# A change to a kernel

A Trainium2 kernel in Tile for eight cores. Each change is traced through the code before it is run; then its result is given, and at the end why.

## The inputs

From the reference program:

~~~python
kernel_name = 'mk_sandwich_d1_jaxref_r4_a0256f'
_drawn_inputs = setup_float32
def setup_float32(seed: int=0):
    np.random.seed(seed)
    _w = jnp.asarray
    def _L0_attn_setup():
        import jax, jax.numpy as jnp
        import numpy as np
        B, T, HID = (16, 128, 256)
        NH, NKV, D = (8, 4, 128)
        THETA = 10000.0
        def _rotate_half(x):
            x1, x2 = (x[..., :x.shape[-1] // 2], x[..., x.shape[-1] // 2:])
            return jnp.concatenate((-x2, x1), axis=-1)
        key = jax.random.key(0)
        k0, k1, k2, k3, k4 = jax.random.split(key, 5)
        s = 0.02
        return {'hidden_states': jax.random.normal(k0, (B, T, HID), dtype=jnp.float32), 'Wq': s * jax.random.normal(k1, (HID, NH * D), dtype=jnp.float32), 'Wk': s * jax.random.normal(k2, (HID, NKV * D), dtype=jnp.float32), 'Wv': s * jax.random.normal(k3, (HID, NKV * D), dtype=jnp.float32), 'Wo': s * jax.random.normal(k4, (NH * D, HID), dtype=jnp.float32)}
    _L0_attn_in = _L0_attn_setup()
    def _L0_ffn_setup():
        import jax, jax.numpy as jnp
        import numpy as np
        N_EXPERTS = 8
        TOP_K = 2
        D_MODEL = 256
        HIDDEN = 1024
        ROUTED_H = 256
        BATCH, SEQ = (2, 1024)
        key = jax.random.key(0)
        ks = jax.random.split(key, 8)
        std = 0.02
        return {'x': jax.random.normal(ks[0], (BATCH, SEQ, D_MODEL), dtype=jnp.float32), 'w12': std * jax.random.normal(ks[1], (N_EXPERTS, 2 * ROUTED_H, D_MODEL), dtype=jnp.float32), 'w3': std * jax.random.normal(ks[2], (N_EXPERTS, D_MODEL, ROUTED_H), dtype=jnp.float32), 'shared_w1': std * jax.random.normal(ks[3], (HIDDEN, D_MODEL), dtype=jnp.float32), 'shared_w2': std * jax.random.normal(ks[4], (HIDDEN, D_MODEL), dtype=jnp.float32), 'shared_w3': std * jax.random.normal(ks[5], (D_MODEL, HIDDEN), dtype=jnp.float32), 'router_w': std * jax.random.normal(ks[6], (N_EXPERTS, D_MODEL), dtype=jnp.float32), 'expert_bias': jnp.zeros((N_EXPERTS,), dtype=jnp.float32)}
    _L0_ffn_in = _L0_ffn_setup()
    _d = {'L0_attn_hidden_states': _L0_attn_in['hidden_states'], 'L0_attn_Wq': _L0_attn_in['Wq'], 'L0_attn_Wk': _L0_attn_in['Wk'], 'L0_attn_Wv': _L0_attn_in['Wv'], 'L0_attn_Wo': _L0_attn_in['Wo'], 'L0_ffn_w12': _L0_ffn_in['w12'], 'L0_ffn_w3': _L0_ffn_in['w3'], 'L0_ffn_shared_w1': _L0_ffn_in['shared_w1'], 'L0_ffn_shared_w2': _L0_ffn_in['shared_w2'], 'L0_ffn_shared_w3': _L0_ffn_in['shared_w3'], 'L0_ffn_router_w': _L0_ffn_in['router_w'], 'L0_ffn_expert_bias': _L0_ffn_in['expert_bias']}
    _x0 = _d['L0_attn_hidden_states']
    _d['L0_attn_hidden_states'] = jax.random.normal(jax.random.fold_in(jax.random.key(0), 1), (16, 512, 256), dtype=_x0.dtype)
    del _x0
    return _d
def setup_float32(seed=0):
    import zlib
    import numpy as np
    out = dict(_drawn_inputs(seed))
    spreads = {'L0_ffn_expert_bias': (0.0, 0.1)}
    factors = {}
    for name, (base, spread) in spreads.items():
        noise = np.random.default_rng([zlib.crc32(name.encode()), seed]).standard_normal(out[name].shape)
        drawn = base * np.exp(spread * noise) if base else spread * noise
        out[name] = jnp.asarray(drawn.astype(out[name].dtype))
    for name, factor in factors.items():
        out[name] = (out[name] * factor).astype(out[name].dtype)
    return out
def setup_inputs():
    return {k: jnp.asarray(v).astype(jnp.bfloat16) for k, v in setup_float32(0).items()}
~~~

## The kernel

This version passes the check below. Parts that the changes do not touch are left out, as marked.

~~~python
from contextlib import ExitStack
import numpy as np
import ml_dtypes
import concourse.bass as bass
from concourse import mybir
from concourse.libnrt import PhysicalAddress, logical_to_physical_core_id
from concourse.replica_groups import get_dma_mask_from_physical
BF = mybir.dt.bfloat16
F = mybir.dt.float32
I32 = mybir.dt.int32
U32 = mybir.dt.uint32
ALU = mybir.AluOpType
ACT = mybir.ActivationFunctionType
ET = mybir.EngineType
AX = mybir.AxisListType
EPS = 1e-5
NH, NKV, T, HID, E = 8, 4, 512, 256, 8
SCALE = 1.0 / float(np.sqrt(128.0))
NT = 15
BAD_AT = 8191.5
def input_shard_spec():
    return {"L0_attn_hidden_states": (("core_a", "core_b", "hbm"), None, None)}
def bf16(a):
    return np.ascontiguousarray(a).astype(ml_dtypes.bfloat16)
def rope_tables():
    d = np.arange(64, dtype=np.float64) * 2.0 / 128.0
    inv = 1.0 / 10000.0**d
    ang = np.outer(inv, np.arange(T, dtype=np.float64))
    cos, sin = np.cos(ang), np.sin(ang)
    return np.stack([bf16(np.concatenate([cos, cos], 0)), bf16(np.concatenate([-sin, sin], 0))], 1)
def small_consts():
    return np.concatenate([bf16(np.eye(128)), bf16(np.triu(np.ones((128, 128)), 1)), bf16(np.ones((128, 128)))], 1)
def route_consts():
    row = np.concatenate([np.arange(8.0), np.arange(4) * 128.0, np.tril(np.ones((8, 8)), -1).ravel(), np.arange(15.0), [0.0]])
    return np.tile(row.astype(np.float32), (128, 1))
def kernel(tc, ins, outs):
# ... lines 37 to 42 left out
    XS = [nc.dram_tensor(f"xslots{b}", [NT * 128, 256], BF) for b in range(2)]
    YS = [nc.dram_tensor(f"yslots{b}", [NT * 128, 256], BF) for b in range(2)]
    es = ExitStack()
    with es:
        W = es.enter_context(tc.sbuf_pool(name="w", bufs=1))
        A = es.enter_context(tc.sbuf_pool(name="act", bufs=1))
        P = es.enter_context(tc.psum_pool(name="ps", bufs=1))
        att = ExitStack()
        Q = att.enter_context(tc.sbuf_pool(name="att", bufs=2))
        M = es.enter_context(tc.sbuf_pool(name="tmp", bufs=2, side="right"))
        def big(dt=F, n=1024):
            return P.tile([128, n], dt, name="big", tag="big", bufs=2)
        def sm(dt=F, n=512):
            return P.tile([128, n], dt, name="sm", tag="sm", bufs=4)
        es.enter_context(tc.manual_schedule(engines={ET.SP, ET.PE, ET.Pool, ET.DVE, ET.Activation}))
        xs = A.tile([128, 8, 256], BF, name="xs")
        xv = x.rearrange("(n p) d -> p n d", p=128)
        cst = W.tile([128, 384], BF, name="cst")
        wq = Q.tile([128, 2, 1024], BF, name="wq", bufs=1)
        wk = Q.tile([128, 2, 512], BF, name="wk", bufs=1)
        wv = Q.tile([128, 2, 512], BF, name="wv", bufs=1)
        cs = Q.tile([128, 2, T], BF, name="cs", bufs=1)
        wo = W.tile([128, 8, 256], BF, name="wo")
        rw = W.tile([8, 256], BF, name="rw")
        rc = W.tile([128, 92], F, name="rc")
        biasb = W.tile([128, 8], BF, name="biasb")
# ... lines 69 to 80 left out
        w1T = W.tile([128, 2, 1024], BF, name="w1T")
        w2T = W.tile([128, 2, 1024], BF, name="w2T")
        w3T = W.tile([128, 8, 256], BF, name="w3T")
        rT = W.tile([128, 2, 16], BF, name="rT")
        weT = W.tile([128, 8, 1536], BF, name="weT")
        neghalf = W.tile([128, 8], F, name="neghalf")
        epst = W.tile([128, 8], F, name="epst")
        zero = W.tile([128, 256], BF, name="zero")
        warm = W.tile([128, 1], F, name="warm")
# ... lines 90 to 92 left out
        nc.scalar.activation(out=warm[:], in_=epst[:, 0:1], func=ACT.Sqrt)
        pw = sm()
        for _ in range(18):
            nc.tensor.matmul(pw[:, 0:256], lhsT=zero[:, 0:128], rhs=zero[:], start=True, stop=True)
        vsb = Q.tile([128, 8, 4, 130], BF, name="vsb", bufs=1)
        nc.gpsimd.memset(vsb[:, :, :, 128:129], 1.0)
        def load_early():
            nc.sync.dma_start(out=wo[:], in_=ins["L0_attn_Wo"][:, :].rearrange("(k p) n -> p k n", p=128))
            nc.sync.dma_start_transpose(out=w1T[:], in_=ins["L0_ffn_shared_w1"][:, :])
            nc.sync.dma_start_transpose(out=w2T[:], in_=ins["L0_ffn_shared_w2"][:, :])
        def load_late():
            nc.sync.dma_start(out=rc[:], in_=rc_d[:, :])
            nc.sync.dma_start(out=biasb[:], in_=ins["L0_ffn_expert_bias"][:].rearrange("(o e) -> o e", o=1).broadcast_to([128, 8]))
            for b in range(2):
                nc.sync.dma_start(out=XS[b][:, :].rearrange("(n p) d -> p n d", p=128), in_=zero[:, None, :].broadcast_to([128, NT, 256]))
            nc.sync.dma_start_transpose(out=w3T[:], in_=ins["L0_ffn_shared_w3"][:, :])
            for e in range(8):
                nc.sync.dma_start_transpose(out=weT[:, e, 0:1024].rearrange("p (k h) -> p k h", k=2), in_=ins["L0_ffn_w12"][e, :, :])
                nc.sync.dma_start_transpose(out=weT[:, e, 1024:1536].rearrange("p (k h) -> p k h", k=2), in_=ins["L0_ffn_w3"][e, :, :])
        def rstd_into(r, var_ap, n):
            ve = M.tile([128, n], F, name="ve", tag=f"ve{n}", bufs=4)
            nc.gpsimd.tensor_tensor(out=ve[:], in0=var_ap, in1=epst[:, 0:n], op=ALU.add)
            nc.gpsimd.tensor_tensor(out=r[:], in0=ve[:], in1=neghalf[:, 0:n], op=ALU.pow)
        def rstd_of(var_ap, n, tag):
            r = A.tile([128, n], F, name="rs" + tag)
            rstd_into(r, var_ap, n)
            return r
        def stats_later(src, mv_out):
            st = M.tile([128, 6], F, name="st", bufs=6)
            nc.vector.bn_stats(out=st[:], in_=src)
            yield
            nc.vector.bn_aggr(out=mv_out, in_=st[:])
        def stats(src, mv_out):
            for _ in stats_later(src, mv_out):
                pass
        xT = Q.tile([128, 2, 1024], BF, name="xT", bufs=1)
        qk = Q.tile([128, 8, 3, T], BF, name="qk", bufs=1)
        def ln_in(b):
            mv = A.tile([128, 4, 2], F, name=f"mv1_{b}")
            xh = Q.tile([128, 4, 256], BF, name="xh")
            rs = M.tile([128, 4], F, name="rs1")
            for n in range(4):
                stats(xs[:, 4 * b + n, :], mv[:, n, :])
            nc.scalar.activation(out=rs[:], in_=mv[:, :, 1], func=ACT.Sqrt, bias=epst[:, 0:1])
            nc.vector.reciprocal(out=rs[:], in_=rs[:])
            for n in range(4):
                nc.vector.tensor_scalar(out=xh[:, n, :], in0=xs[:, 4 * b + n, :], scalar1=mv[:, n, 0:1], scalar2=rs[:, n : n + 1], op0=ALU.subtract, op1=ALU.mult)
            return xh
        def ln_turn(b, xh, hh):
            pt = sm(BF, 1024)
            for n in (2 * hh, 2 * hh + 1):
                for k in range(2):
                    o = k * 256 + (n - 2 * hh) * 128
                    nc.tensor.transpose(pt[:, o : o + 128], xh[:, n, k * 128 : (k + 1) * 128], ident)
            c0 = b * 512 + hh * 256
            nc.scalar.copy(out=xT[:, :, c0 : c0 + 256], in_=pt[:, 0:512].rearrange("p (k t) -> p k t", k=2))
        turning = []
        def turn_step():
            if turning:
                turning.pop(0)()
        def qk_chunk(b, c, pool_t2):
            p = big()
            for i in range(2):
                h = 2 * c + i
# ... lines 157 to 160 left out
            raw = Q.tile([128, 2, T], BF, name="raw", bufs=4)
            swp = Q.tile([128, 2, T], BF, name="swp", bufs=11)
            nc.scalar.copy(out=raw[:], in_=p[:].rearrange("p (i t) -> p i t", i=2))
            nc.sync.dma_start(out=swp[0:64], in_=raw[64:128])
            nc.sync.dma_start(out=swp[64:128], in_=raw[0:64])
# ... lines 166 to 168 left out
            def second():
                eng = nc.gpsimd if pool_t2 else nc.vector
                eng.tensor_tensor(out=swp[:], in0=swp[:], in1=sb, op=ALU.mult)
            def both():
                nc.vector.tensor_tensor(out=dst, in0=dst, in1=swp[:], op=ALU.add)
# ... lines 174 to 176 left out
            else:
                turning.append(lambda: (second(), both()))
        def v_tile(b, n):
            p = sm()
            for k in range(2):
                nc.tensor.matmul(p[:], lhsT=xT[:, k, (4 * b + n) * 128 : (4 * b + n + 1) * 128], rhs=wv[:, k, :], start=(k == 0), stop=(k == 1))
            nc.scalar.copy(out=vsb[:, 4 * b : 4 * b + 4, n, 0:128], in_=p[:].rearrange("p (g d) -> p g d", g=4))
        def qkv(b):
            for ci, c in enumerate([4, 0, 1, 5, 2, 3]):
                qk_chunk(b, c, ci in ((1, 3, 5), (1, 3))[b])
                yield
                if ci in (1, 2):
                    for n in (2 * ci - 2, 2 * ci - 1):
                        v_tile(b, n)
                        yield
        osb = A.tile([128, 8, 4, 2, 128], BF, name="osb")
        rl = A.tile([128, 2, 32], F, name="rl")
        rlv = rl[:].rearrange("p b (i h) -> p b i h", i=4)
        PARTS = ([(0, 512)], [(1, 384)], [(2, 256), (3, 128)])
        def attn(b):
            def score(g, widths, ptiles):
                p = big()
                tot = sum(w for _, w in widths)
                pt = Q.tile([128, 2, tot], BF, name=f"pt{widths[0][0]}", bufs=3)
                for i in range(2):
                    off = 0
                    for j, w in widths:
                        nc.tensor.matmul(p[:, i * 512 + off : i * 512 + off + w], lhsT=qk[:, 4 * b + g, 2, j * 128 : (j + 1) * 128], rhs=qk[:, 4 * b + g, i, j * 128 : 512], start=True, stop=True)
                        off += w
                nc.scalar.activation(out=pt[:], in_=p[:].rearrange("p (i t) -> p i t", i=2)[:, :, 0:tot], func=ACT.Exp, scale=SCALE)
                off = 0
                for j, w in widths:
                    nc.gpsimd.affine_select(out=pt[:, :, off : off + 128], in_=pt[:, :, off : off + 128], pattern=[[0, 2], [1, 128]], compare_op=ALU.is_ge, fill=0.0, base=0, channel_multiplier=-1)
                    ptiles.append((pt, off))
                    off += w
            def weighted(g, i, ptiles):
                po = sm()
                for h in range(2):
                    for j in range(i + 1):
                        pt, off = ptiles[j]
                        s = off + (i - j) * 128
                        nc.tensor.matmul(po[:, h * 129 : (h + 1) * 129], lhsT=pt[:, h, s : s + 128], rhs=vsb[:, 4 * b + g, j, 0:129], start=(j == 0), stop=(j == i))
                pov = po[:, 0:258].rearrange("p (h d) -> p h d", h=2)
                r2 = rlv[:, b, i, 2 * g : 2 * g + 2]
                nc.vector.reciprocal(out=r2, in_=pov[:, :, 128])
                yield
                nc.vector.tensor_tensor(out=osb[:, 4 * b + g, i, :, :], in0=pov[:, :, 0:128], in1=r2[:, :, None].broadcast_to([128, 2, 128]), op=ALU.mult)
            prev = []
            for w in PARTS:
                score(0, w, prev)
                yield []
            for g in range(4):
                cur = []
                for w, rows in zip(PARTS, ((0, 1), (2,), (3,))):
                    if g < 3:
                        score(g + 1, w, cur)
                    yield [weighted(g, i, prev) for i in rows]
                prev = cur
        def range_flag():
            ok = A.tile([128, 64], F, name="ok")
            okb = A.tile([128, 64], BF, name="okb")
            flat = rl[:].rearrange("p b n -> p (b n)")
            nc.vector.tensor_scalar(out=ok[:], in0=flat, scalar1=1e-20, scalar2=None, op0=ALU.is_ge)
            nc.vector.scalar_tensor_tensor(out=okb[:], in0=flat, scalar=1e30, in1=ok[:], op0=ALU.is_le, op1=ALU.mult)
            yield
            pf = sm()
            nc.tensor.matmul(pf[0:1, 0:64], lhsT=ones[:, 0:1], rhs=okb[:], start=True, stop=True)
            cnt = A.tile([1, 1], F, name="okc")
            nc.vector.tensor_reduce(out=cnt[:], in_=pf[0:1, 0:64], axis=AX.X, op=ALU.add)
            bad = flag["bad"] = A.tile([1, 1], I32, name="bad")
            nc.vector.tensor_scalar(out=bad[:], in0=cnt[:], scalar1=BAD_AT, scalar2=None, op0=ALU.is_lt)
            yield
        flag = {}
        def one(ap):
            return ap.rearrange("p o d -> p (o d)")
        def one2(ap):
            return ap.rearrange("p o q d -> p (o q d)")
        def attn_true_max():
            with tc.For_i(0, 8) as bg:
                with tc.For_i(0, 2) as r:
                    for i in range(4):
                        n = (i + 1) * 128
                        p = sm()
                        nc.tensor.matmul(p[:, 0:n], lhsT=one2(qk[:, bass.ds(bg, 1), bass.ds(r, 1), i * 128 : n]), rhs=one(qk[:, bass.ds(bg, 1), 2, 0:n]), start=True, stop=True)
                        s = Q.tile([128, 512], F, name="fs", tag="swp", bufs=11)
                        nc.scalar.copy(out=s[:, 0:n], in_=p[:, 0:n])
                        nc.gpsimd.affine_select(out=s[:, i * 128 : n], in_=s[:, i * 128 : n], pattern=[[-1, 128]], compare_op=ALU.is_ge, fill=-3.0e38, base=0, channel_multiplier=1)
                        m = M.tile([128, 1], F, name="fm")
                        nc.vector.tensor_reduce(out=m[:], in_=s[:, 0:n], axis=AX.X, op=ALU.max)
                        nc.vector.tensor_scalar(out=s[:, 0:n], in0=s[:, 0:n], scalar1=m[:], scalar2=None, op0=ALU.subtract)
                        pe = Q.tile([128, 1024], BF, name="fp", tag="raw", bufs=4)
                        nc.scalar.activation(out=pe[:, 0:n], in_=s[:, 0:n], func=ACT.Exp, scale=SCALE)
                        tp = sm(BF, 1024)
                        for j in range(i + 1):
                            nc.tensor.transpose(tp[:, j * 128 : (j + 1) * 128], pe[:, j * 128 : (j + 1) * 128], ident)
                        ts = Q.tile([128, 1024], BF, name="ft", tag="raw", bufs=4)
                        nc.vector.tensor_copy(out=ts[:, 0:n], in_=tp[:, 0:n])
                        po = sm()
                        for j in range(i + 1):
                            nc.tensor.matmul(po[:, 0:129], lhsT=ts[:, j * 128 : (j + 1) * 128], rhs=one(vsb[:, bass.ds(bg, 1), j, 0:129]), start=(j == 0), stop=(j == i))
                        rr = M.tile([128, 1], F, name="fr")
                        nc.vector.reciprocal(out=rr[:], in_=po[:, 128:129])
                        nc.vector.tensor_scalar(out=one2(osb[:, bass.ds(bg, 1), i, bass.ds(r, 1), :]), in0=po[:, 0:128], scalar1=rr[:], scalar2=None, op0=ALU.mult)
        def post_again():
            with tc.For_i(0, 4) as i:
                pt = sm(BF, 1024)
                for h in range(8):
                    nc.tensor.transpose(pt[:, h * 128 : (h + 1) * 128], one(osb[:, h // 2, bass.ds(i, 1), h % 2, :]), ident)
                oT = Q.tile([128, 8, 128], BF, name="fo", tag="swp", bufs=11)
                nc.scalar.copy(out=oT[:], in_=pt[:].rearrange("p (h t) -> p h t", h=8))
                pa = sm()
                for h in range(8):
                    nc.tensor.matmul(pa[:, 0:256], lhsT=oT[:, h, :], rhs=wo[:, h, :], start=(h == 0), stop=(h == 7))
                ma, mb = M.tile([128, 2], F, name="fma"), M.tile([128, 2], F, name="fmb")
                ra, rb = M.tile([128, 1], F, name="fra"), M.tile([128, 1], F, name="frb")
                xa = M.tile([128, 256], F, name="fxa", bufs=1)
                stats(pa[:, 0:256], ma[:])
                rstd_into(ra, ma[:, 1:2], 1)
                nc.vector.scalar_tensor_tensor(out=xa[:], in0=pa[:, 0:256], scalar=ra[:], in1=one(xs[:, bass.ds(i, 1), :]), op0=ALU.mult, op1=ALU.add)
                stats(xa[:], mb[:])
                rstd_into(rb, mb[:, 1:2], 1)
                nc.vector.tensor_copy(out=one(x1[:, bass.ds(i, 1), :]), in_=xa[:])
                nc.vector.scalar_tensor_tensor(out=nca[:, bass.ds(i, 1)], in0=ma[:, 0:1], scalar=-1.0, in1=ra[:], op0=ALU.mult, op1=ALU.mult)
                xb = M.tile([128, 256], BF, name="fxb", bufs=1)
                nc.vector.tensor_scalar(out=xb[:], in0=xa[:], scalar1=mb[:, 0:1], scalar2=rb[:], op0=ALU.subtract, op1=ALU.mult)
                nc.vector.tensor_copy(out=one(xh2[:, bass.ds(i, 1), :]), in_=xb[:])
                pf = sm(BF, 1024)
                for k in range(2):
                    nc.tensor.transpose(pf[:, k * 128 : (k + 1) * 128], xb[:, k * 128 : (k + 1) * 128], ident)
                for k in range(2):
                    nc.scalar.copy(out=x2T[:, k, bass.ds(i * 128, 128)], in_=pf[:, k * 128 : (k + 1) * 128])
        def shared_h_again(b, units):
            hs = hs_of[b]
            with tc.For_i(0, units) as j:
                p = big()
                for half in range(2):
                    for k in range(2):
                        nc.tensor.matmul(p[:, half * 512 : (half + 1) * 512], lhsT=(w1T, w2T)[half][:, k, bass.ds(j * 128, 128)], rhs=x2T[:, k, b * 512 : (b + 1) * 512], start=(k == 0), stop=(k == 1))
                s = M.tile([128, 512], BF, name="silu", bufs=3)
                nc.scalar.activation(out=s[:], in_=p[:, 0:512], func=ACT.Silu)
                nc.vector.tensor_tensor(out=one(hs[:, bass.ds(j, 1), :]), in0=s[:], in1=p[:, 512:1024], op=ALU.mult)
        x1 = A.tile([128, 8, 256], F, name="x1")
        nca = A.tile([128, 8], F, name="nca")
        xh2 = A.tile([128, 8, 256], BF, name="xh2")
        x2T = A.tile([128, 2, 1024], BF, name="x2T")
        turns = {}
        def post(b, order):
            mva = A.tile([128, 4, 2], F, name=f"mva{b}")
            mvb = A.tile([128, 4, 2], F, name=f"mvb{b}")
            oTs, pas, rsa = {}, {}, {}
            def turn(i):
                pt = sm(BF, 1024)
                for h in range(8):
                    nc.tensor.transpose(pt[:, h * 128 : (h + 1) * 128], osb[:, 4 * b + h // 2, i, h % 2, :], ident)
                if i not in oTs:
                    oTs[i] = M.tile([128, 8, 128], BF, name="oT", bufs=4)
                nc.scalar.copy(out=oTs[i][:], in_=pt[:].rearrange("p (h t) -> p h t", h=8))
                yield
            turns[b] = turn
            rsb = {}
            def project(i):
                n = 4 * b + i
                pa = pas[i] = sm()
                for h in range(8):
                    nc.tensor.matmul(pa[:, 0:256], lhsT=oTs[i][:, h, :], rhs=wo[:, h, :], start=(h == 0), stop=(h == 7))
                yield from stats_later(pa[:, 0:256], mva[:, i, :])
                if "P" not in order:
                    rsa[i] = rstd_of(mva[:, i, 1:2], 1, f"a{n}")
            def residual(i):
                n = 4 * b + i
                nc.vector.scalar_tensor_tensor(out=x1[:, n, :], in0=pas[i][:, 0:256], scalar=rsa[i][:], in1=xs[:, n, :], op0=ALU.mult, op1=ALU.add)
                nc.vector.scalar_tensor_tensor(out=nca[:, n : n + 1], in0=mva[:, i, 0:1], scalar=-1.0, in1=rsa[i][:], op0=ALU.mult, op1=ALU.mult)
                yield
                yield from stats_later(x1[:, n, :], mvb[:, i, :])
                if "P" not in order:
                    rsb[i] = rstd_of(mvb[:, i, 1:2], 1, f"b{n}")
            def both(mv, rs, tag, j):
                r = rstd_of(mv[:, 2 * j : 2 * j + 2, 1], 2, f"{tag}{b}{j}")
                for q in range(2):
                    rs[2 * j + q] = r[:, q : q + 1]
                yield
            def normal(i):
                n = 4 * b + i
                nc.vector.tensor_scalar(out=xh2[:, n, :], in0=x1[:, n, :], scalar1=mvb[:, i, 0:1], scalar2=rsb[i][:], op0=ALU.subtract, op1=ALU.mult)
                yield
            def flip(i):
                n = 4 * b + i
                pt = sm(BF, 1024)
                for k in range(2):
                    nc.tensor.transpose(pt[:, k * 128 : (k + 1) * 128], xh2[:, n, k * 128 : (k + 1) * 128], ident)
                nc.scalar.copy(out=x2T[:, :, n * 128 : (n + 1) * 128], in_=pt[:, 0:256].rearrange("p (k t) -> p k t", k=2))
                yield
            fs = {"T": turn, "A": project, "B": residual, "C": normal, "F": flip, "P": lambda j: both(mva, rsa, "p", j), "Q": lambda j: both(mvb, rsb, "q", j)}
            for slot in order.split():
                yield [fs[slot[0]](int(slot[1]))]
        gate = A.tile([128, 8, 2], F, name="gate")
        idx = A.tile([128, 8, 2], I32, name="idx")
        eis = {}
        keep = {}
        def kept(name, b, shape, dt, pool=A):
            if (name, b) not in keep:
                keep[name, b] = pool.tile(shape, dt, name=f"{name}{b}", bufs=1)
            return keep[name, b]
        def route(b):
            pr = sm()
            for i in range(4):
                for k in range(2):
                    nc.tensor.matmul(pr[:, i * 8 : (i + 1) * 8], lhsT=x2T[:, k, (4 * b + i) * 128 : (4 * b + i + 1) * 128], rhs=rT[:, k, 0:8], start=(k == 0), stop=(k == 1))
            sc = kept("sc", b, [128, 4, 8], F)
            nc.scalar.activation(out=sc[:], in_=pr[:, 0:32].rearrange("p (i e) -> p i e", i=4), func=ACT.Tanh, scale=0.5)
            yield
            nc.vector.tensor_scalar(out=sc[:], in0=sc[:], scalar1=0.5, scalar2=0.5, op0=ALU.mult, op1=ALU.add)
            sel = M.tile([128, 4, 8], F, name="sel")
            nc.vector.tensor_tensor(out=sel[:], in0=sc[:], in1=biasb[:, None, :].broadcast_to([128, 4, 8]), op=ALU.add)
            m8 = M.tile([128, 4, 8], F, name="m8")
            mi = M.tile([128, 4, 8], U32, name="mi")
            for i in range(4):
                nc.vector.max(out=m8[:, i, :], in_=sel[:, i, :])
            for i in range(4):
                nc.vector.max_index(out=mi[:, i, :], in_max=m8[:, i, :], in_values=sel[:, i, :])
            yield
            mf = M.tile([128, 4, 2], F, name="mf")
            nc.vector.tensor_copy(out=mf[:], in_=mi[:, :, 0:2])
            oh = kept("oh", b, [128, 4, 2, 8], F)
            nc.vector.tensor_tensor(out=oh[:], in0=mf[:, :, :, None].broadcast_to([128, 4, 2, 8]), in1=rc[:, None, None, 0:8].broadcast_to([128, 4, 2, 8]), op=ALU.is_equal)
            ohs = kept("ohs", b, [128, 4, 8], BF)
            nc.vector.tensor_tensor(out=ohs[:], in0=oh[:, :, 0, :], in1=oh[:, :, 1, :], op=ALU.add)
            yield
            pc = sm()
            for i in range(4):
                nc.tensor.matmul(pc[:, 32:40], lhsT=ones, rhs=ohs[:, i, :], start=(i == 0), stop=(i == 3))
            for i in range(4):
                nc.tensor.matmul(pc[:, i * 8 : i * 8 + 8], lhsT=upper, rhs=ohs[:, i, :], start=True, stop=(i == 0))
                for q in range(i):
                    nc.tensor.matmul(pc[:, i * 8 : i * 8 + 8], lhsT=ones, rhs=ohs[:, q, :], start=False, stop=(q == i - 1))
            gt = M.tile([128, 8, 4], F, name="gt")
            nc.vector.tensor_tensor(out=gt[:], in0=pc[:, 32:40, None].broadcast_to([128, 8, 4]), in1=rc[:, None, 8:12].broadcast_to([128, 8, 4]), op=ALU.is_gt)
            nt = kept("nt", b, [128, 8], F)
            nc.vector.tensor_reduce(out=nt[:], in_=gt[:], axis=AX.X, op=ALU.add)
            yield
            cm = M.tile([128, 8, 8], F, name="cm")
            nc.vector.tensor_tensor(out=cm[:], in0=nt[:, None, :].broadcast_to([128, 8, 8]), in1=rc[:, 12:76].rearrange("p (a b) -> p a b", a=8), op=ALU.mult)
            first = kept("first", b, [128, 8], F)
            nc.vector.tensor_reduce(out=first[:], in_=cm[:], axis=AX.X, op=ALU.add)
            pm = kept("pm", b, [128, 4, 8], F)
            nc.vector.scalar_tensor_tensor(out=pm[:], in0=first[:, None, :].broadcast_to([128, 4, 8]), scalar=128.0, in1=pc[:, 0:32].rearrange("p (i e) -> p i e", i=4), op0=ALU.mult, op1=ALU.add)
            yield
            pp = M.tile([128, 4, 2, 8], F, name="pp")
            nc.vector.tensor_tensor(out=pp[:], in0=oh[:], in1=pm[:, :, None, :].broadcast_to([128, 4, 2, 8]), op=ALU.mult)
            pf = M.tile([128, 4, 2], F, name="pf")
            nc.vector.tensor_reduce(out=pf[:], in_=pp[:], axis=AX.X, op=ALU.add)
            nc.vector.tensor_copy(out=idx[:, 4 * b : 4 * b + 4, :], in_=pf[:])
            yield
        def route_ids(b):
            nt, first, oh, sc = (keep[name, b] for name in ("nt", "first", "oh", "sc"))
            last = M.tile([1, 8], F, name="last")
            nc.vector.tensor_tensor(out=last[:], in0=first[0:1, :], in1=nt[0:1, :], op=ALU.add)
            le = M.tile([1, 15, 8], F, name="le")
            nc.vector.tensor_tensor(out=le[:], in0=rc[0:1, 76:91, None].broadcast_to([1, 15, 8]), in1=last[:, None, :].broadcast_to([1, 15, 8]), op=ALU.is_ge)
            ef = M.tile([1, 16], F, name="ef")
            nc.vector.tensor_reduce(out=ef[:, 0:15], in_=le[:], axis=AX.X, op=ALU.add)
            ei = A.tile([1, 16], I32, name=f"ei{b}")
            nc.vector.tensor_scalar(out=ei[:, 0:15], in0=ef[:, 0:15], scalar1=7.0, scalar2=None, op0=ALU.min)
            eis[b] = ei
            yield
            tg = M.tile([128, 4, 2, 8], F, name="tg")
            nc.vector.tensor_tensor(out=tg[:], in0=oh[:], in1=sc[:, :, None, :].broadcast_to([128, 4, 2, 8]), op=ALU.mult)
            nc.vector.tensor_reduce(out=gate[:, 4 * b : 4 * b + 4, :], in_=tg[:], axis=AX.X, op=ALU.add)
            yield
        def route_scatter(b):
            sc_ins = []
            for i in range(4):
                for k in range(2):
                    n = 4 * b + i
                    d = nc.gpsimd.indirect_dma_start(out=XS[b][:, :], out_offset=bass.IndirectOffsetOnAxis(ap=idx[:, n, k : k + 1], axis=0), in_=xh2[:, n, :], in_offset=None)
                    for q in sc_ins:
                        tc.declare_no_dep(d.ins, q, reason="every (token, choice) has a slot of its own")
                    sc_ins.append(d.ins)
                    yield
        osend = A.tile([128, 8, 256], BF, name="osend")
        hs_of = {}
        late = []
        def flush():
            while late:
                late.pop(0)()
        def shared_h(b):
            ts = slice(b * 512, (b + 1) * 512)
            hs = hs_of[b] = kept("hs", b, [128, 8, 512], BF, C if b else A)
            def unit(j):
                if b and j % 3 == 2:
                    p = [sm(), sm()]
                else:
                    pb = big()
                    p = [pb[:, 0:512], pb[:, 512:1024]]
                for half in range(2):
                    for k in range(2):
                        wsrc = (w1T if half == 0 else w2T)[:, k, j * 128 : (j + 1) * 128]
                        nc.tensor.matmul(p[half][:, 0:512], lhsT=wsrc, rhs=x2T[:, k, ts], start=(k == 0), stop=(k == 1))
                s = M.tile([128, 512], BF, name="silu", bufs=3)
                nc.scalar.activation(out=s[:], in_=p[0][:, 0:512], func=ACT.Silu)
                flush()
                late.append(lambda: nc.vector.tensor_tensor(out=hs[:, j, :], in0=s[:], in1=p[1][:, 0:512], op=ALU.mult))
            for j in range(8):
                unit(j)
                yield
        def shared_y(b, i, js=range(8), stop=False, py=None):
            py = py or sm()
            for j in js:
                nc.tensor.matmul(py[:, 0:256], lhsT=hs_of[b][:, j, i * 128 : (i + 1) * 128], rhs=w3T[:, j, :], start=(j == 0), stop=stop and j == 7)
            return py
        def sparse_load(b, between=lambda a, z: None):
            xg = []
            for a, z in ((0, 4), (4, 8), (8, 12), (12, 15)):
                xg.append(C.tile([128, 2, (z - a) * 128], BF, name=f"xg{a}", bufs=1))
                nc.sync.dma_start_transpose(out=xg[-1][:], in_=XS[b][a * 128 : z * 128, :])
                between(a, z)
            return xg
        def expert_load(b, tiles):
            for a in range(tiles[0], tiles[-1] + 1, 4):
                z = min(a + 4, tiles[-1] + 1)
                _, vals = nc.values_load_multi_w_load_instructions(eis[b][0:1, a:z], engines=[ET.SP], min_val=0, max_val=7, skip_runtime_bounds_check_because="a count of experts clamped to 7")
                for t in range(a, z):
                    we[b, t] = C.tile([128, 1024], BF, name=f"we{t}", bufs=1)
                    nc.sync.dma_start(out=we[b, t][:], in_=weT[:, bass.ds(vals[t - a], 1), 0:1024].rearrange("p o m -> p (o m)"))
        we = {}
        def sparse(b, xg):
            pairs = [(t, min(2, NT - t)) for t in range(0, NT, 2)]
            hps, ev = {}, {}
            def load_ids(u):
                if u < len(pairs):
                    t0, w = pairs[u]
                    _, vals = nc.values_load_multi_w_load_instructions(eis[b][0:1, t0 : t0 + w], engines=[ET.PE], min_val=0, max_val=7, skip_runtime_bounds_check_because="a count of experts clamped to 7")
                    ev.update({t0 + q: v for q, v in enumerate(vals)})
            def up(u):
                t0, w = pairs[u]
                p = big()
                for q in range(w):
                    t = t0 + q
# ... lines 515 to 519 left out
                s = M.tile([128, 2, 256], BF, name="silu", bufs=3)
                nc.scalar.activation(out=s[:, 0:w, :], in_=pv[:, 0:w, 0:256], func=ACT.Silu)
                hps[u] = C.tile([128, 2, 256], BF, name="hp", bufs=4)
                nc.vector.tensor_tensor(out=hps[u][:, 0:w, :], in0=s[:, 0:w, :], in1=pv[:, 0:w, 256:512], op=ALU.mult)
            def down(u):
                t0, w = pairs[u]
                py = sm()
                for q in range(w):
                    for k in range(2):
                        nc.tensor.matmul(py[:, q * 256 : (q + 1) * 256], lhsT=hps[u][:, q, k * 128 : (k + 1) * 128], rhs=weT[:, bass.ds(ev[t0 + q], 1), 1024 + k * 256 : 1024 + (k + 1) * 256].rearrange("p o m -> p (o m)"), start=(k == 0), stop=(k == 1))
                ys = C.tile([128, 2, 256], BF, name="ys", bufs=3)
                nc.scalar.copy(out=ys[:, 0:w, :], in_=py[:, 0 : 256 * w].rearrange("p (q d) -> p q d", d=256))
                (nc.sync if b and u >= 6 else nc.scalar).dma_start(out=YS[b][t0 * 128 : (t0 + w) * 128, :].rearrange("(q p) d -> p q d", p=128), in_=ys[:, 0:w, :])
            load_ids(0)
            load_ids(1)
            yield
            for u in range(len(pairs) + 2):
                load_ids(u + 2)
                if u < len(pairs):
                    up(u)
                if u >= 2:
                    down(u - 2)
                yield
        def gather(b, i):
            yg = C.tile([128, 2, 256], BF, name="yg", bufs=4)
            for k in range(2):
                n = 4 * b + i
                nc.gpsimd.indirect_dma_start(out=yg[:, k, :], out_offset=None, in_=YS[b][:, :], in_offset=bass.IndirectOffsetOnAxis(ap=idx[:, n, k : k + 1], axis=0))
            return yg
        mvy = A.tile([128, 8, 2], F, name="mvy")
        rsy = {}
        def gate_diag(n):
            dg = C.tile([128, 2, 128], BF, name="dg", bufs=8)
            for k in range(2):
                nc.vector.tensor_scalar(out=dg[:, k, :], in0=ident, scalar1=gate[:, n, k : k + 1], scalar2=None, op0=ALU.mult)
            return dg
        def add_routed(n, py, dg, yg, tail, held=None):
            if held is not None:
                nc.tensor.matmul(py[:, 0:256], lhsT=ident, rhs=held, start=True, stop=False)
            for k in range(2):
                nc.tensor.matmul(py[:, 0:256], lhsT=dg[:, k, :], rhs=yg[:, k, :], start=False, stop=(k == 1))
            stats(py[:, 0:256], mvy[:, n, :])
            if tail:
                rsy[n] = A.tile([128, 1], F, name=f"rsy{n}")
                nc.scalar.activation(out=rsy[n][:], in_=mvy[:, n, 1:2], func=ACT.Sqrt, bias=epst[:, 0:1])
            else:
                rsy[n] = rstd_of(mvy[:, n, 1:2], 1, f"y{n}")
        def finish(n, py, tail=False):
            if tail:
                z = C.tile([128, 256], F, name="z")
                nc.vector.reciprocal(out=rsy[n][:], in_=rsy[n][:])
                nc.vector.tensor_scalar(out=z[:], in0=py[:, 0:256], scalar1=mvy[:, n, 0:1], scalar2=rsy[n][:], op0=ALU.subtract, op1=ALU.mult)
                nc.vector.tensor_tensor(out=osend[:, n, :], in0=z[:], in1=x1[:, n, :], op=ALU.add)
                return
            acc = C.tile([128, 256], F, name="acc")
            cb = M.tile([128, 1], F, name="cb")
            nc.vector.scalar_tensor_tensor(out=acc[:], in0=py[:, 0:256], scalar=rsy[n][:], in1=x1[:, n, :], op0=ALU.mult, op1=ALU.add)
            nc.vector.scalar_tensor_tensor(out=cb[:], in0=mvy[:, n, 0:1], scalar=rsy[n][:], in1=nca[:, n : n + 1], op0=ALU.mult, op1=ALU.subtract, reverse1=True)
            nc.scalar.activation(out=osend[:, n, :], in_=acc[:], func=ACT.Identity, bias=cb[:])
        def together(gens):
            gens = list(gens)
            while gens:
                for g in list(gens):
                    if next(gens[gens.index(g)], gens) is gens:
                        gens.remove(g)
        def group(gen, count=1):
            return [g for _ in range(count) for g in next(gen, None) or ()]
        def step(gen, count=1):
            for _ in range(count):
                together(next(gen, None) or ())
        def drain(gen):
            for gens in gen:
                together(gens or ())
        def own_store(a, z):
            nc.sync.dma_start(out=out[a * 128 : z * 128, :].rearrange("(n p) d -> p n d", p=128), in_=osend[:, a:z, :])
        xh_0 = ln_in(0)
        ln_turn(0, xh_0, 0)
        ln_turn(0, xh_0, 1)
        xh_1 = ln_in(1)
        nc.scalar.activation(out=warm[:], in_=epst[:, 0:1], func=ACT.Exp)
        q0, q1 = qkv(0), qkv(1)
        step(q0, 2)
        ln_turn(1, xh_1, 0)
        step(q0, 2)
        ln_turn(1, xh_1, 1)
        step(q0, 2)
        for _ in range(4):
            turn_step()
            step(q0)
        for _ in range(10):
            turn_step()
            step(q1)
        load_early()
        a0 = attn(0)
        for t in range(15):
            turn_step()
            step(a0)
        while turning:
            turn_step()
        load_late()
        prt = sm(BF, 1024)
        for k in range(2):
            nc.tensor.transpose(prt[:, k * 16 : k * 16 + 8], rw[:, k * 128 : (k + 1) * 128], ident[0:8, 0:8])
        nc.vector.tensor_copy(out=rT[:, :, 0:8], in_=prt[:, 0:32].rearrange("p (k e) -> p k e", k=2)[:, :, 0:8])
        a1, p0, r0 = attn(1), post(0, "T0 T1 A0 T2 A1 B0 T3 A2 B1 C0 A3 B2 C1 F0 B3 C2 F1 C3 F2 F3"), route(0)
        for t in range(15):
            front = group(p0, 2)
            together(front + group(a1))
            if t == 14:
                step(r0)
        drain(a1)
        h0, f, p1 = shared_h(0), range_flag(), post(1, "T0 T1 T2 T3 A0 A1 P0 A2 B0 B1 A3 Q0 P1 C0 C1 B2 B3 F0 F1 Q1 C2 C3 F2 F3")
        step(f)
        step(r0)
        step(h0)
        step(f)
        step(r0)
        step(p1, 2)
        step(r0)
        step(h0)
        step(r0, 2)
        step(h0)
        flush()
        rv = nc.values_load(flag["bad"][0:1, 0:1], min_val=0, max_val=1, skip_runtime_bounds_check_because="a comparison result")
        with tc.If(rv > 0):
            attn_true_max()
            post_again()
            shared_h_again(0, 3)
            together([turns[1](0), turns[1](1)])
            again = route(0)
            step(again, 6)
        att.close()
        C = es.enter_context(tc.sbuf_pool(name="moe", bufs=2))
        nc.scalar.activation(out=warm[:], in_=epst[:, 0:1], func=ACT.Silu)
        r1 = route(1)
        r0i, r0s = route_ids(0), route_scatter(0)
        step(r0i)
        expert_load(0, range(NT))
        ysh = C.tile([128, 4, 256], BF, name="ysh", bufs=1)
        pys = {}
        def early_y():
            for js in (range(5), range(5, 6)):
                for i in range(2):
                    pys[i] = shared_y(0, i, js, py=pys.get(i))
                    yield
        def held_y(i):
            py = shared_y(0, i, *((range(6, 8), True, pys[i]) if i < 2 else (range(8), True)))
            nc.scalar.copy(out=ysh[:, i, :], in_=py[:, 0:256])
        L = {"y": early_y(), "r": r1, "p": p1, "s": r0s, "i": r0i, "h": h0, "f": iter(lambda: flush(), 1)}
        for slot in "s s p p s p p p s s p pp p p p h h pp f s s s h pp pp p f h y y pp f h pp y y r f r r i".split():
            together([g for what in slot for g in group(L[what])])
        drain(h0)
        flush()
        drain(r0s)
        drain(r0i)
        xg0 = sparse_load(0)
        s0 = sparse(0, xg0)
        for i in range(3):
            held_y(i)
        step(s0)
        step(r1, 3)
        held_y(3)
        r1i, r1s = route_ids(1), route_scatter(1)
        drain(r1s)
        step(s0)
        step(r1i)
        expert_load(1, range(0, 2))
        for u in range(1, 4):
            step(s0)
            expert_load(1, range(2 * u, 2 * u + 2))
        step(s0)
        drain(r1i)
        step(s0, 3)
        xg1 = sparse_load(1, lambda a, z: expert_load(1, range(8 + a // 2, min(10 + a // 2, NT))))
        s1, h1 = sparse(1, xg1), shared_h(1)
        step(s1)
        step(h1)
        step(s0)
        step(h1)
        step(s0)
        step(h1)
        flush()
        step(s1)
        drain(s0)
        step(s1)
        yg0 = [gather(0, i) for i in range(4)]
        dg0 = [gate_diag(i) for i in range(4)]
        pys = {}
        def routed_0(i):
            pys[i] = sm()
            add_routed(i, pys[i], dg0[i], yg0[i], False, held=ysh[:, i, :])
        step(s1)
        dgs = []
        for i in range(4):
            dgs.append(gate_diag(4 + i))
            step(s1)
        routed_0(0)
        step(s1)
        routed_0(1)
        step(s1)
        finish(0, pys[0])
        routed_0(2)
        step(s1)
        drain(s1)
        routed_0(3)
# ... lines 725 to 727 left out
        rx = [osb[:].rearrange("p a b c d -> p (a b c d)")[:, 0:7168], C.tile([128, 7168], BF, name="rx", bufs=1)[:]]
# ... lines 729 to 731 left out
        with tc.collective(replica_groups=[list(range(8))], shared_outs=rx, shared_ins=[xg1[-1][:]], sems=len(pieces)) as cc:
            def ship(sends, takes):
                for arm in tc.SwitchCoreId([ET.Pool, ET.SP]):
                    rank = arm.logical % 8
                    base = arm.logical - rank
                    def phys(r):
                        return PhysicalAddress.from_phys(logical_to_physical_core_id(base + r, arm.node_id_4), node_id=arm.node_id_4)
                    if rank:
                        for pi in sends:
                            a, z = pieces[pi]
                            dst = phys(0)
                            cc.remote_dma(
# ... lines 744 to 747 left out
                                routing_id=dst.rid,
                                dma_engine_mask=get_dma_mask_from_physical(arm.pa.phys, dst.phys),
                            )
                        continue
                    own_store(pieces[takes[0]][0], pieces[takes[-1]][1]) if takes[-1] < 2 else None
                    if 0 in takes:
                        cc.wait_entry_barrier(synchronizes=[])
                    tot = sum(bin(get_dma_mask_from_physical(phys(r).phys, arm.pa.phys)).count("1") for r in range(1, 8))
                    for pi in takes:
                        a, z = pieces[pi]
# ... lines 758 to 781 left out
~~~

## The check

Each version is built for the chip and then run in the instruction-level simulator with its race detector on. The run must end, and the outputs must be finite and agree with the reference within bounds. A version can fail by a data race, a semaphore race, a deadlock, NaN or inf, wrong values, a read of memory that it has not written, or a refusal by the build. The simulator fills memory that was never written with NaN and refuses most reads of bytes that still belong to an earlier tile. Tile gives a tile its slot at its first write; tiles of one tag take their slots in the order in which the code first writes them, while other ready work may be reordered; a deadlock over slots is found when the kernel is built.

## Change 1, to the kernel above

~~~diff
--- before.py
+++ after.py
@@ -256,7 +256,7 @@
                 with tc.For_i(0, 2) as r:
                     for i in range(4):
                         n = (i + 1) * 128
-                        p = sm()
+                        p = big()
                         nc.tensor.matmul(p[:, 0:n], lhsT=one2(qk[:, bass.ds(bg, 1), bass.ds(r, 1), i * 128 : n]), rhs=one(qk[:, bass.ds(bg, 1), 2, 0:n]), start=True, stop=True)
                         s = Q.tile([128, 512], F, name="fs", tag="swp", bufs=11)
                         nc.scalar.copy(out=s[:, 0:n], in_=p[:, 0:n])
@@ -266,12 +266,12 @@
                         nc.vector.tensor_scalar(out=s[:, 0:n], in0=s[:, 0:n], scalar1=m[:], scalar2=None, op0=ALU.subtract)
                         pe = Q.tile([128, 1024], BF, name="fp", tag="raw", bufs=4)
                         nc.scalar.activation(out=pe[:, 0:n], in_=s[:, 0:n], func=ACT.Exp, scale=SCALE)
-                        tp = sm(BF, 1024)
+                        tp = big(BF, 2048)
                         for j in range(i + 1):
                             nc.tensor.transpose(tp[:, j * 128 : (j + 1) * 128], pe[:, j * 128 : (j + 1) * 128], ident)
                         ts = Q.tile([128, 1024], BF, name="ft", tag="raw", bufs=4)
                         nc.vector.tensor_copy(out=ts[:, 0:n], in_=tp[:, 0:n])
-                        po = sm()
+                        po = big()
                         for j in range(i + 1):
                             nc.tensor.matmul(po[:, 0:129], lhsT=ts[:, j * 128 : (j + 1) * 128], rhs=one(vsb[:, bass.ds(bg, 1), j, 0:129]), start=(j == 0), stop=(j == i))
                         rr = M.tile([128, 1], F, name="fr")
@@ -279,11 +279,11 @@
                         nc.vector.tensor_scalar(out=one2(osb[:, bass.ds(bg, 1), i, bass.ds(r, 1), :]), in0=po[:, 0:128], scalar1=rr[:], scalar2=None, op0=ALU.mult)
         def post_again():
             with tc.For_i(0, 4) as i:
-                pt = sm(BF, 1024)
+                pt = big(BF, 2048)
                 for h in range(8):
                     nc.tensor.transpose(pt[:, h * 128 : (h + 1) * 128], one(osb[:, h // 2, bass.ds(i, 1), h % 2, :]), ident)
                 oT = Q.tile([128, 8, 128], BF, name="fo", tag="swp", bufs=11)
-                nc.scalar.copy(out=oT[:], in_=pt[:].rearrange("p (h t) -> p h t", h=8))
+                nc.scalar.copy(out=oT[:], in_=pt[:, 0:1024].rearrange("p (h t) -> p h t", h=8))
                 pa = sm()
                 for h in range(8):
                     nc.tensor.matmul(pa[:, 0:256], lhsT=oT[:, h, :], rhs=wo[:, h, :], start=(h == 0), stop=(h == 7))
@@ -319,7 +319,7 @@
         nca = A.tile([128, 8], F, name="nca")
         xh2 = A.tile([128, 8, 256], BF, name="xh2")
         x2T = A.tile([128, 2, 1024], BF, name="x2T")
-        turns = {}
+        stages = {}
         def post(b, order):
             mva = A.tile([128, 4, 2], F, name=f"mva{b}")
             mvb = A.tile([128, 4, 2], F, name=f"mvb{b}")
@@ -332,11 +332,12 @@
                     oTs[i] = M.tile([128, 8, 128], BF, name="oT", bufs=4)
                 nc.scalar.copy(out=oTs[i][:], in_=pt[:].rearrange("p (h t) -> p h t", h=8))
                 yield
-            turns[b] = turn
             rsb = {}
             def project(i):
                 n = 4 * b + i
-                pa = pas[i] = sm()
+                if i not in pas:
+                    pas[i] = sm()
+                pa = pas[i]
                 for h in range(8):
                     nc.tensor.matmul(pa[:, 0:256], lhsT=oTs[i][:, h, :], rhs=wo[:, h, :], start=(h == 0), stop=(h == 7))
                 yield from stats_later(pa[:, 0:256], mva[:, i, :])
@@ -367,8 +368,9 @@
                 nc.scalar.copy(out=x2T[:, :, n * 128 : (n + 1) * 128], in_=pt[:, 0:256].rearrange("p (k t) -> p k t", k=2))
                 yield
             fs = {"T": turn, "A": project, "B": residual, "C": normal, "F": flip, "P": lambda j: both(mva, rsa, "p", j), "Q": lambda j: both(mvb, rsb, "q", j)}
+            stages[b] = lambda slots: [fs[slot[0]](int(slot[1])) for slot in slots.split()]
             for slot in order.split():
-                yield [fs[slot[0]](int(slot[1]))]
+                yield stages[b](slot)
         gate = A.tile([128, 8, 2], F, name="gate")
         idx = A.tile([128, 8, 2], I32, name="idx")
         eis = {}
@@ -628,24 +630,29 @@
             if t == 14:
                 step(r0)
         drain(a1)
-        h0, f, p1 = shared_h(0), range_flag(), post(1, "T0 T1 T2 T3 A0 A1 P0 A2 B0 B1 A3 Q0 P1 C0 C1 B2 B3 F0 F1 Q1 C2 C3 F2 F3")
+        before = "T0 T1 T2 T3 A0 A1"
+        h0, f, p1 = shared_h(0), range_flag(), post(1, before + " P0 A2 B0 B1 A3 Q0 P1 C0 C1 B2 B3 F0 F1 Q1 C2 C3 F2 F3")
         step(f)
+        step(p1)
+        step(r0)
+        step(p1)
+        step(r0)
+        step(f)
+        step(p1)
         step(r0)
         step(h0)
-        step(f)
+        step(r0)
+        step(p1)
         step(r0)
         step(p1, 2)
-        step(r0)
-        step(h0)
-        step(r0, 2)
-        step(h0)
         flush()
         rv = nc.values_load(flag["bad"][0:1, 0:1], min_val=0, max_val=1, skip_runtime_bounds_check_because="a comparison result")
         with tc.If(rv > 0):
             attn_true_max()
             post_again()
-            shared_h_again(0, 3)
-            together([turns[1](0), turns[1](1)])
+            shared_h_again(0, 1)
+            for g in stages[1](before):
+                together([g])
             again = route(0)
             step(again, 6)
         att.close()
@@ -666,7 +673,7 @@
             py = shared_y(0, i, *((range(6, 8), True, pys[i]) if i < 2 else (range(8), True)))
             nc.scalar.copy(out=ysh[:, i, :], in_=py[:, 0:256])
         L = {"y": early_y(), "r": r1, "p": p1, "s": r0s, "i": r0i, "h": h0, "f": iter(lambda: flush(), 1)}
-        for slot in "s s p p s p p p s s p pp p p p h h pp f s s s h pp pp p f h y y pp f h pp y y r f r r i".split():
+        for slot in "p p s s p p h p s p p f s s pp h pp f h pp f s s s p h pp f h pp f y y h y y f h r f r r i".split():
             together([g for what in slot for g in group(L[what])])
         drain(h0)
         flush()
~~~

### Trace

1. The hunks in order.
 - `attn_true_max`: `p`, `tp` and `po` move from PSUM tag `sm` to `big`; `tp` becomes `big(BF, 2048)`.
 - `post_again`: `pt` becomes `big(BF, 2048)`, and its copy reads `pt[:, 0:1024]`.
 - `turns` becomes `stages`; `project` reuses `pas[i]` if it exists; `stages[b]` builds stage generators from a slot string.
 - Before the If: `p1` advances six stages instead of two, and `h0` one unit instead of three.
 - In the If: `shared_h_again(0, 1)`, then `stages[1](before)`.
 - The interleaving string of `L` is rewritten.

2. PSUM sizes. `big` is `[128, 1024]` F: 4096 bytes, two banks, `bufs=2`, so four banks. `sm` is 2048 bytes with `bufs=4`, so four banks. All 8 banks are taken. `big(BF, 2048)` is 2048 × 2 = 4096 bytes, the same slot size, so the tag does not grow. Neither does any SBUF tag.

3. Does a matmul or transpose now cross a bank? `p[:, 0:n]` has n at most 512 fp32, which is 2048 bytes and lies in the first bank. `tp` is written up to column 512 in BF, 1024 bytes. `pt` is written by eight transposes up to column 1024 in BF, 2048 bytes, exactly the first bank. `po[:, 0:129]` takes 516 bytes. The Trainium skill limits one matmul output to one bank, and each output keeps to that. The transposes write BF from BF inputs in unit-step runs of 128, the pairing case the skill gives as right. The copy's source is 1024 columns viewed as `(h t)` with h=8, t=128, matching `oT`. Only written columns are read.

4. Two `big` slots in `attn_true_max`: can they jam? In one trip `p` is last read by the copy into `s`, `tp` by the copy into `ts`, `po` by the `tensor_scalar` into `osb`. At most one is needed by the dependency chain at a time: `po`'s matmuls need `ts`, so `tp` has been read. Trip i=0, middle i=2 and last i=3 behave alike. The open question is an outer `big` tile. Only `h0` unit 0 could hold one, through the lambda in `late`; `flush()` before `values_load` emits its multiply. No outer `big` tile is live in the If.

5. Stage counts before the If. `p1` calls: 1+1+1+1+2 = 6, giving T0 T1 T2 T3 A0 A1, which is exactly `before`. `r0`: one at t==14, then five single steps, total 6; `route` has six yields, so `idx` for b=0 is written. `f`: two steps, so `flag["bad"]` is written before `values_load`. `h0`: one, so unit 0.

6. `sm` slots there. T0, T1, `pf`, T2, `pc`, T3 are transient; `pc` is allocated on the fourth step of `r0` and last read by `pm` on the fifth, before A0. Then `pas[0]` and `pas[1]` take two slots and stay live across the If until B0 and B1. Does the If then run short of slots? `post_again` needs `pa` then `pf`; `pa` is last read for `xa`, ahead of `pf`'s transposes. Each turn takes one `sm`; `project` takes none, because `if i not in pas` is false. `route` takes `pr` and then `pc`. Two free slots suffice.

7. Would a strict rotation of slots bring `pas[0]`'s slot up while it is held? The existing early-y schedule answers this: `pys[0]` and `pys[1]` were held past the flips of F2 and F3 and past `pr`, that is, more than four `sm` tiles, and `held_y` read them later. Tile allocates from a free pool, so a held slot is passed over.

8. `stages[1]` exists: it is assigned in the generator body ahead of the first yield, and `p1` has been stepped. `stages[1](before)` makes six generators; `together([g])` runs each to its end, including the `bn_aggr` after `project`'s yield. `oTs[0..3]` exist, so `turn` rewrites the same tiles. `turns` has no printed use left.

9. Is anything computed before the If left stale when the branch is taken? `osb` is rewritten for all eight (b, g) rows. For b=0, `post_again` rewrites `x1`, `nca`, `xh2` and `x2T`, `shared_h_again(0, 1)` redoes unit 0, and `again` steps `route(0)` six times. For b=1, the six stages had written `oTs[0..3]`, `pas[0..1]` and `mva[0..1]`, and the six rerun stages rewrite exactly those. P0 comes after the If, and so reads the new `mva`. A2 and A3 read redone `oTs`. No scatter has yet been issued.

10. If the branch is not taken, `pas[0]` and `pas[1]` keep closed accumulation groups. Each has its own bank, so a `start=True` elsewhere clears no bits of theirs, and B0 and B1 only read data. Repeating `project` starts with `start=(h == 0)`, which overwrites. Tile tracks reader against rewriting matmul on the same tile.

11. The new string, `p` stages. Eighteen remain: P0 A2 B0 B1 A3 Q0 P1 C0 C1 B2 B3 F0 F1 Q1 C2 C3 F2 F3. The string gives p p, p p, p, p p = 7 (to P1), then pp C0 C1, pp B2 B3, pp F0 F1, p Q1, pp C2 C3, pp F2 F3: 18. `rsa[0..1]` come from P0 before B0; `mvb` 0 and 1 from B0 and B1 before Q0; `rsb` from Q0 before C0; P1 before B2; Q1 before C2. No missing dictionary key.

12. `s`: 2+1+2+3 = 8, all eight scatters. `h`: seven, hence units 1 to 7. The first `y y` reads `hs` units 0 to 4; five `h` entries and an `f` precede it, so units 0 to 5 are flushed. The second `y y` reads unit 5, already written. Units 6 and 7 are read by `held_y`, after `drain(h0)` and `flush()`. No unwritten `hs` is read.

13. Slots along the string. A2 is a third held `sm` tile; B0 and B1 release two before A3. B2 and B3 release the others before the flips. With both `pys` held, `pr` has two slots left, and `held_y(2)` follows the first two. `h0` uses `big` alone: an `f` stands between every two `h` entries, so unit j is flushed before unit j+1 takes its slot. In-order engine queues therefore find no cycle: A2 waits on nothing behind it, and B0 waits only on P0, A0 and `xs`.

14. `oT` in `M` has `bufs=4`; `p1` takes four after `p0` finished (30 group calls for 20 stages), and no later `oT` tile is created. `M` and `P` outlive `att.close()`, so `pas` and `oTs[2..3]` survive it. Omitted parts of `qk_chunk`, `route_ids`, `sparse` and `ship` are not altered by the diff.

15. Weighing. The riskiest new access is B0's read of `pas[0]`, PSUM held across the If and rewritten within it. `if i not in pas` keeps it one tile, and moving three tiles to `big` leaves enough `sm` slots. No fault found on either branch; the forecast is that it passes.

Verdict before the run: it passes the check (chance of passing: 85 in 100).

### Result

The version passed the check.

## Why change 1 passed

A near version deadlocked:

~~~text
concourse.bass_interp.DeadlockException: Deadlock detected!
Tile sm_1231 (needed by I-1207, BassTileLoopBlock from kernel.py::255) is waiting for a slot of tag 'sm' (without tag= or offset=, a tile's tag is its name) of pool 'ps' (bufs=4); only 2 of that tag's slots are held (by sm_1174, sm_1186), but this control-flow block can't start until as many are free as its body uses.
If the tiles on a line above must be live at the same time, raise bufs= for their tag or give some of them another tag.
Core 0 deadlocked waiting for tile slot sm_1231 (space=PSUM, bytes=262144, tag=Some("sm_ps_101")) in instruction I-1207
[cut]
~~~

From that version to this one (the hunks that bear on the fault; one other is left out):

~~~diff
--- before.py
+++ after.py
@@ -257,5 +257,5 @@
                     for i in range(4):
                         n = (i + 1) * 128
-                        p = sm()
+                        p = big()
                         nc.tensor.matmul(p[:, 0:n], lhsT=one2(qk[:, bass.ds(bg, 1), bass.ds(r, 1), i * 128 : n]), rhs=one(qk[:, bass.ds(bg, 1), 2, 0:n]), start=True, stop=True)
                         s = Q.tile([128, 512], F, name="fs", tag="swp", bufs=11)
@@ -267,10 +267,10 @@
                         pe = Q.tile([128, 1024], BF, name="fp", tag="raw", bufs=4)
                         nc.scalar.activation(out=pe[:, 0:n], in_=s[:, 0:n], func=ACT.Exp, scale=SCALE)
-                        tp = sm(BF, 1024)
+                        tp = big(BF, 2048)
                         for j in range(i + 1):
                             nc.tensor.transpose(tp[:, j * 128 : (j + 1) * 128], pe[:, j * 128 : (j + 1) * 128], ident)
                         ts = Q.tile([128, 1024], BF, name="ft", tag="raw", bufs=4)
                         nc.vector.tensor_copy(out=ts[:, 0:n], in_=tp[:, 0:n])
-                        po = sm()
+                        po = big()
                         for j in range(i + 1):
                             nc.tensor.matmul(po[:, 0:129], lhsT=ts[:, j * 128 : (j + 1) * 128], rhs=one(vsb[:, bass.ds(bg, 1), j, 0:129]), start=(j == 0), stop=(j == i))
@@ -280,9 +280,9 @@
         def post_again():
             with tc.For_i(0, 4) as i:
-                pt = sm(BF, 1024)
+                pt = big(BF, 2048)
                 for h in range(8):
                     nc.tensor.transpose(pt[:, h * 128 : (h + 1) * 128], one(osb[:, h // 2, bass.ds(i, 1), h % 2, :]), ident)
                 oT = Q.tile([128, 8, 128], BF, name="fo", tag="swp", bufs=11)
-                nc.scalar.copy(out=oT[:], in_=pt[:].rearrange("p (h t) -> p h t", h=8))
+                nc.scalar.copy(out=oT[:], in_=pt[:, 0:1024].rearrange("p (h t) -> p h t", h=8))
                 pa = sm()
                 for h in range(8):
~~~

The easiest place to break is the `tc.If`. By then `p1` has run `T0 T1 T2 T3 A0 A1`, so `pas[0]` and `pas[1]` hold two of the four `sm` slots until B0 and B1, which come after the If.

The deciding rule, for a control-flow block whose body uses none of the held tiles, comes from the message: it can't start until as many slots of a tag are free as its body uses. The near version kept `p = sm()`, `tp = sm(BF, 1024)` and `po = sm()` inside the loops of `attn_true_max`. Its run stopped at I-1207, a `BassTileLoopBlock`, waiting for `sm_1231`, with only `sm_1174` and `sm_1186` held. Those two are likely `pas[0]` and `pas[1]`. Two slots were free, so the loop asked for more than two.

`p = big()`, `tp = big(BF, 2048)` and `po = big()` bring that loop's `sm` demand to zero. `pt = big(BF, 2048)` cuts the `sm` tiles of `post_again` from three to two, `pa` and `pf`, which fit the free pair; leaving `pt` in `sm` alone was not run. `flush()` before `values_load` emits the last read of `h0` unit 0, so no outer `big` tile stays held.

The kernel before change 1 kept these tiles in `sm` safely, because `p1` had run only T0 and T1 and no `pas` tile of `p1` was held there.

On a chip. No chip run of this version is shown, and a pass in the simulator leaves that open.

The trace in hindsight. The forecast was right. Step 6 decided it: two slots held, two free, and the If fits. Its test, like step 4's "At most one is needed by the dependency chain at a time", counts live tiles; that test would also have cleared the near version, whose loop needs its slots free before it starts.

Step 15, "moving three tiles to `big`": four moved, `p`, `tp`, `po` and `pt`.

Step 7, "more than four `sm` tiles": in the old string three tiles follow the two `pys` before `held_y`, namely F2, F3 and `pr`; the total is five.

Step 14, "30 group calls for 20 stages": the loop calls `group(p0, 2)` 15 times, which allows 30 draws for 20 stages, so `p0` has still finished. The same step names omitted parts of `route_ids`, but that function is printed in full.

Step 7's free pool was inferred from passing code. The run settles that the If's slot demand fits beside the two held tiles.

To carry over. When PSUM tiles that the block's body does not use are kept live across a Tile `If` or `For_i`, subtract them from their tag's `bufs` and compare the rest with the slots the block's body uses of that tag, not with what its dependency chain needs at one moment.
